# Cross-attention followed by a top-two routed LoRA gated feed-forward, with residuals

A Trainium2 kernel in raw Bass, and a series of changes to it. Each change is traced through the code, then its result is given.

The kernel handles eight batches of 128 rows in two phases, with one hand-written instruction stream per engine and counting semaphores as the only order between streams. In the attention phase the PE computes `scores`, `scoresT` and `pv` per batch and head while the vector engine takes maxima and normalises, the ACT exponentiates, and gpsimd makes the low halves of the split Q, K and weights and adds the residual. In the feed-forward phase each of `NC = 2` column blocks runs `NS = 18` stages: the PE's `stage` fills a `GU_BANK`, the ACT and the vector engine gate it into `hid`, `high_h` and `low_h` split it into one of `NH = 4` slots, and `down` consumes that slot `LAG = 3` stages later. Routing (`logits`, `choose`, `weigh`, `masks`) is threaded between these stages and, for the first block, also between the last `scoresT` calls. The eight PSUM banks are reused for many purposes, so most PE waits guard either data or the last reader of a bank.

## The inputs

The reference program's inputs, by name, type and shape:

~~~text
x: float32 [8, 128, 256]
ctx_2048: float32 [8, 128, 256]
L0_ffn_Wg: float32 [704, 256]
L0_ffn_Wu: float32 [704, 256]
L0_ffn_Wd: float32 [256, 704]
L0_ffn_Wr: float32 [8, 256]
L0_ffn_Ag: float32 [8, 16, 256]
L0_ffn_Bg: float32 [8, 704, 16]
L0_ffn_Au: float32 [8, 16, 256]
L0_ffn_Bu: float32 [8, 704, 16]
L0_ffn_Ad: float32 [8, 16, 704]
L0_ffn_Bd: float32 [8, 256, 16]
~~~

## The kernel

This version passes the check below. Parts that the changes do not touch are left out, as marked.

~~~python
from contextlib import ExitStack
import concourse.bass as bass
from concourse import mybir
F32 = mybir.dt.float32
F32R = mybir.dt.float32r
I32 = mybir.dt.int32
U32 = mybir.dt.uint32
ALU = mybir.AluOpType
ACT = mybir.ActivationFunctionType
AX = mybir.AxisListType
B, R, D = 8, 128, 256
H, HD = 8, 16
SCALE = float(HD) ** -0.5
F = 704
E, RANK = 8, 16
LORA = 2.0
EPS = 1e-5
NT = B * R
KD = D // 128
MT = (F + 127) // 128
TAIL = F - (MT - 1) * 128
C = 512
NC = NT // C
TC = C // 128
ORDER = [0, 2, 4, 6, 1, 3, 5, 7]
NQ = 3
NH = 4
LAG = 3
MAXROW = 96
RSQRT_SEED = 0x5F3759DF
RSQRT_STEPS = 12
PIECES = [("wr", KD * E), ("ag", KD * 128), ("au", KD * 128), ("wg", KD * MT * 128), ("wu", KD * (MT - 1) * 128),
          ("bg", MT * 128), ("bu", MT * 128), ("wd", MT * D), ("ad", MT * 128), ("bd", D)]
AT = {}
NW = 0
# ... lines 36 to 38 left out
WPARTS = 8
WP = NW // WPARTS
STACK_Q, STACK_K = (0, 0, 1), (0, 1, 0)
def parts_to(name):
    return -(-(AT[name] + dict(PIECES)[name]) // WP)
def xattn_lora_ffn_kernel(nc, x, ctx_in, ctxT, weights, sel, out):
# ... lines 45 to 48 left out
    scratch = nc.dram_tensor("scratch", [B, 4, R, D], F32, kind="Internal").ap()
    with ExitStack() as ctx:
        def sb(name, shape, dt=F32, to=None):
            return (to or ctx).enter_context(nc.sbuf_tensor(name, shape, dt))
        def sem(name):
            return ctx.enter_context(nc.semaphore(name))
        bank = [ctx.enter_context(nc.psum_tensor(f"bank{i}", [128, 512], F32)) for i in range(8)]
        S_BANK, ST_BANK, MAX_BANK, UZ_BANK = [bank[0], bank[1], bank[7]], bank[2:4], bank[4], bank[5:7]
        GU_BANK, O_BANK, D_BANK = [bank[0:2], bank[2:4]], bank[4:6], bank[6:8]
        LOGIT_BANK = [bank[4], bank[7]]
        Z_BANK = [[bank[0], bank[1]], [bank[3], bank[3]]]
        MASK_BANK = [[bank[4], bank[7], bank[4], bank[7]], [bank[3]] * 4]
# ... lines 61 to 80 left out
        Q = sb("Q", [128, NQ, H, D], F32R, to=att)
        K = sb("K", [128, NQ, H, D], F32R, to=att)
        V = sb("V", [128, 2, 2, H, 32], to=att)
        ones = sb("ones", [128, 2, 32], to=att)
        P = sb("P", [128, H, 2, D], to=att)
# ... lines 86 to 188 left out
        def W(part, name, at_col, n):
            a = AT[name] + at_col
            return (w_hi, w_lo)[part][:, a:a + n]
        PASSES = [(0, 0), (1, 0), (0, 1)]
        STAGES = [(m, kind) for m0 in range(0, MT, 2) for kind in range(3) for m in (m0, m0 + 1)]
        NS = len(STAGES)
        READ, CHOSEN, SELECTED = 2, 12, 18
# ... lines 196 to 207 left out
        def _(sp):
            def load(dst, src, g, done):
                b0, b1 = ((0, 1), (1, 2), (2, 4), (4, B))[g]
                sp.dma_start(dst[:, b0:b1, :], src[:, b0:b1, :]).then_inc(done[g], 16)
            def write_k(b):
                sp.wait_ge(lo_k, b + 1)
# ... lines 214 to 219 left out
            def stacks(b, buf, half0, halves, wrote, loaded):
# ... lines 221 to 223 left out
                elif b == 0:
                    sp.wait_ge(c_zero0k if buf is K else c_zero0q, 1)
                else:
                    sp.wait_ge(c_zero, 2 * b)
# ... lines 228 to 237 left out
            def stack_q(b):
                stacks(b, Q, 0, STACK_Q, wrote_q, q_loaded)
            def load_weights(w):
                if w >= 2:
                    sp.wait_ge(w_lo_done, w - 1)
# ... lines 243 to 265 left out
            sp.wait_ge(rows_loaded[0], 16)
            sp.dma_start(ct_sb[:, 2:B, :, :], tv[:, 2:B, :, :]).then_inc(s_ctxT[1], 16)
            load_weights(0)
            for b in range(B - 1):
                if b + NQ < B:
                    write_k(b + NQ)
                    write_q(b + NQ)
                    stack_k(b + NQ)
                    stack_q(b + NQ)
                load_weights(b + 1)
            for c in range(NC):
                for o in range(2):
                    n = 2 * c + o
                    sp.wait_ge(y_done, n + 1)
                    sp.dma_start(ov[:, TC * c + 2 * o:TC * c + 2 * o + 2, :],
                                 y_sb[:, n % 2, :].rearrange("p (t d) -> p t d", d=D)).then_inc(s_out[n % 2], 16)
            sp.wait_ge(s_out[0], 16 * NC)
            sp.wait_ge(s_out[1], 16 * NC)
        @block.gpsimd
        def _(pool):
            def zero(buf, n, done):
                pool.memset(buf[:, n, :, :].bitcast(U32), 0).then_inc(done, 1)
            def low_k(b):
                if b >= 2:
                    pool.wait_ge(wrote_k[b % 2], 16 * (b // 2))
                pool.wait_ge(hi_k, b + 1)
                pool.tensor_tensor(split[:, b % 2, 3, :], c_sb[:, b, :], split[:, b % 2, 2, :].bitcast(F32),
                                   ALU.subtract).then_inc(lo_k, 1)
            def low_q(b):
                if b >= 2:
                    pool.wait_ge(wrote_q[b % 2], 16 * (b // 2))
                pool.wait_ge(hi_q, b + 1)
                pool.tensor_tensor(split[:, b % 2, 1, :], qf[:, b % 2, :], split[:, b % 2, 0, :].bitcast(F32),
                                   ALU.subtract).then_inc(lo_q, 1)
            def values(b):
                r = b % 2
                pool.wait_ge(s_ctxT[min(b // 2, 1)], 16)
                if b == 0:
                    pool.wait_ge(c_vzero, 1)
                if b >= 2:
                    pool.wait_ge(uz_done, 2 * (b - 1))
                src = ct_sb[:, b, :, :].rearrange("p k (g t c) -> p k g t c", t=2, c=HD)
                dst = V[:, r, :, :, :].rearrange("p k (g t) c -> p k g t c", t=2)
                pool.tensor_copy(dst[:, :, :, 0, 0:16], src[:, :, :, 0, :])
                pool.tensor_copy(dst[:, :, :, 1, 16:32], src[:, :, :, 1, :]).then_inc(v_ready, 1)
            def residual(b):
                pool.wait_ge(at_done, b + 1)
                if b == 0:
                    pool.wait_ge(c_sel, 1)
                pool.tensor_tensor(x1[:, b, :], x_sb[:, b, :], at[:, b % 2, :], ALU.add).then_inc(x1_done, 1)
            def low_w(w):
                cols = slice(w * WP, (w + 1) * WP)
                pool.wait_ge(w_hi_done, w + 1)
                pool.tensor_tensor(w_lo[:, cols], w_raw[:, w % 2, :], w_hi[:, cols].bitcast(F32),
                                   ALU.subtract).then_inc(w_lo_done, 1)
            def widen(c):
                pool.wait_ge(r_step, SELECTED * c + SELECTED)
                if c >= 1:
                    pool.wait_ge(mask_ready, 4 * c)
                for i in (2, 3):
                    pool.tensor_scalar(wide_out(i), repeated(i), LORA, None, ALU.mult).then_inc(wide_rest, 1)
            zero(Q, 0, c_zero0q)
            pool.memset(ident[:, :], 0.0).then_inc(c_ident, 1)
# ... lines 329 to 346 left out
            values(0)
            low_k(3)
            low_q(3)
            for b in range(B):
                if 1 <= b and b + 3 < B:
                    low_k(b + 3)
                    low_q(b + 3)
                if b + 1 < B:
                    values(b + 1)
                if 1 <= b < B - 1:
                    residual(b - 1)
                    low_w(b - 1)
                if b == 6:
                    for e in range(E):
                        last = pool.memset(rev[:, :, e:e + 1], float(E - e))
                    last.then_inc(c_rev, 1)
            low_w(B - 2)
            widen(0)
            residual(B - 2)
            residual(B - 1)
            low_w(WPARTS - 1)
            widen(1)
        @block.scalar
        def _(act):
            def high_k(b):
                act.wait_ge(s_ctx[group(b)], 16)
                if b >= 2:
                    act.wait_ge(wrote_k[b % 2], 16 * (b // 2))
# ... lines 375 to 380 left out
            def high_w(w):
                act.wait_ge(s_w[w], 16)
                act.activation(w_hi[:, w * WP:(w + 1) * WP], w_raw[:, w % 2, :], ACT.Copy).then_inc(w_hi_done, 1)
            def max_rows(b):
                act.wait_ge(mt_ready, b + 1)
                if b >= 2:
                    act.wait_ge(rows_loaded[b % 2], 16 * (b // 2))
                act.activation(mx_rows[:, b % 2, :], MAX_BANK[0:16, 0:D], ACT.Copy).then_inc(mt_copied, 1)
                act.wait_ge(mt_copied, b + 1)
                if b >= NQ:
                    act.wait_ge(st_ready, H * (b - NQ + 1))
                act.dma_start(Q[MAXROW:MAXROW + 16, b % NQ, :, :].bitcast(F32),
                              mx_rows[:, b % 2, :].bitcast(F32).rearrange("p (a m) -> p a m", a=1).to_broadcast([16, H, D]))\
                    .then_inc(rows_loaded[b % 2], 16)
# ... lines 395 to 413 left out
            def exp_logits(c):
                act.wait_ge(r_step, SELECTED * c + READ)
                if c >= 1:
                    act.wait_ge(r_step, SELECTED * c)
                act.activation(pr[:, :, :], lg[:, :, :], ACT.Exp).then_inc(r_exp, 1)
            def high_z(c, k):
                act.wait_ge(z_masked, 4 * c + k + 1)
                act.activation(z_hi[:, c, k // 2, k % 2, :], z[:, k // 2, k % 2, :], ACT.Copy).then_inc(z_hi_done, 1)
            def copy_mask(c, k):
                act.wait_ge(mask_ready, 4 * c + 2 + k + 1)
                act.activation(weight_mask[:, c, k, :], MASK_BANK[c][2 + k][:, :], ACT.Copy).then_inc(mask_copied, 1)
            def gate(n):
                m, kind = STAGES[n % NS]
                p = TAIL if m == MT - 1 else 128
                act.wait_ge(gu_ready, n + 1)
                if n >= 2:
                    act.wait_ge(hid_done, n - 1)
                act.activation(silu[0:p, n % 2, :], GU_BANK[m % 2][0][0:p, :], ACT.Silu).then_inc(silu_done, 1)
# ... lines 432 to 438 left out
            def high_a(c, o):
# ... lines 440 to 443 left out
                half = slice(o * C // 2, (o + 1) * C // 2)
                act.activation(a_hi[:, half], low[:, 0, half], ACT.Copy).then_inc(a_hi_done, 1)
            high_k(0)
            high_k(1)
# ... lines 448 to 484 left out
            high_w(WPARTS - 1)
            gate(0)
            copy_mask(0, 0)
            high_z(0, 2)
            high_z(0, 3)
            high_h(0)
            gate(1)
            copy_mask(0, 1)
            for n in range(2, NC * NS):
                for step in (high_h, gate) if n in (NS, NC * NS - 1) else (gate, high_h):
                    step(n - (step is high_h))
                if n in (2, 4):
                    high_x(n // 2 + 1)
                if n == 5:
                    copy_logits(1)
                if n == 7:
                    exp_logits(1)
                if n in (12, 13):
                    copy_z(1, n - 12)
                if n == 15:
                    high_z(1, 0)
                    high_z(1, 1)
                if n == 16:
                    high_z(1, 2)
                    high_z(1, 3)
# ... lines 510 to 520 left out
        def _(pe):
            def scores(b, i):
                n, q, h = H * b + i, b % NQ, ORDER[i]
                if i == 0:
                    pe.wait_ge(k_loaded[q], 16 * len(STACK_K) * (b // NQ + 1))
                    pe.wait_ge(q_loaded[q], 16 * len(STACK_Q) * (b // NQ + 1))
                if n >= 3:
                    pe.wait_ge(max_done, n - 2)
                for mh in range(2):
                    mm = pe.matmul(S_BANK[n % 3][:, mh * D:(mh + 1) * D], Q[0:96, q, h, mh * 128:(mh + 1) * 128],
                                   K[0:96, q, h, :], start=True, stop=True)
                mm.then_inc(s_ready, 1)
            def scoresT(b, i):
                n, q, h = H * b + i, b % NQ, ORDER[i]
                if i == 0:
                    if b < NQ:
                        if b == 0:
                            pe.wait_ge(c_sel, 1)
                        else:
                            pe.wait_ge(s_sel[b], 16)
                    pe.wait_ge(rows_loaded[b % 2], 16 * (b // 2 + 1))
                if n >= 2:
                    pe.wait_ge(exp_done, n - 1)
                rows = MAXROW + 16
                for nh in range(2):
                    mm = pe.matmul(ST_BANK[n % 2][:, nh * D:(nh + 1) * D], K[0:rows, q, h, nh * 128:(nh + 1) * 128],
                                   Q[0:rows, q, h, :], start=True, stop=True)
                mm.then_inc(st_ready, 1)
            def max_rows(b):
                pe.wait_ge(mx_lo, b + 1)
                if b >= 1:
                    pe.wait_ge(mt_copied, b)
                if b == B - 1:
                    pe.wait_ge(xT_hi_done, 1)
                    pe.wait_ge(xT_lo_done, 1)
                for mh in range(2):
                    mm = pe.matmul(MAX_BANK[0:16, mh * 128:(mh + 1) * 128],
                                   mx_split[:, b % 2, mh, :, :].bitcast(F32).rearrange("p a h -> p (a h)"),
                                   ident[:, :], start=True, stop=True)
                mm.then_inc(mt_ready, 1)
            def pv(b, s, halves=(0, 1)):
                if halves[0] == 0:
                    pe.wait_ge(exp_done, H * b + 4 * (s + 1))
                uz = UZ_BANK[b % 2]
                if s == 0 and halves[0] == 0:
                    pe.wait_ge(v_ready, b + 1)
                    if b >= 2:
                        pe.wait_ge(at_done, b - 1)
                for nh in halves:
                    for p in range(4):
                        pe.matmul(uz[32 * p:32 * p + 32, 0:D], V[:, b % 2, nh, 2 * p + s, :], P[:, 4 * s + p, nh, :],
                                  start=(s == 0 and nh == 0), stop=(s == 1 and nh == 1), skip_group_check=True)
                    for p in range(4):
                        mm = pe.matmul(uz[32 * p:32 * p + 32, D:2 * D], ones[:, s, :], P[:, 4 * s + p, nh, :],
                                       start=False, stop=(s == 1 and nh == 1), skip_group_check=True)
                if halves[-1] == 1:
                    mm.then_inc(uz_done, 1)
            def turn_x(p):
                pe.wait_ge(xn_done, 2 * p + 2)
                if p == 0:
                    pe.wait_ge(mt_copied, B - 1)
                if p == 1:
                    pe.wait_ge(max_done, H * B)
                if p == 2:
                    pe.wait_ge(mask_copied, 2)
                if p == 3:
                    pe.wait_ge(xT_hi_done, p)
                    pe.wait_ge(xT_lo_done, p)
                for b in (2 * p, 2 * p + 1):
                    for k in range(KD):
                        mm = pe.transpose(turned(p)[:, b % 2, k, :], xn2[:, b % 4, k * 128:(k + 1) * 128], ident[:, :])
                mm.then_inc(xT_ready, 1)
            pe.wait_ge(c_ident, 2)
            pe.wait_ge(c_ones, 2)
            xT = (xT_hi, xT_lo)
            def logits(c):
                pe.wait_ge(xT_hi_done, 2 * c + 2)
                pe.wait_ge(xT_lo_done, 2 * c + 2)
                if c == 0:
                    pe.wait_ge(w_lo_done, parts_to("wr"))
                    pe.wait_ge(mt_copied, B)
                for i, (wp, xp) in enumerate(PASSES):
                    for k in range(KD):
                        mm = pe.matmul(LOGIT_BANK[c][0:E, :], W(wp, "wr", k * E, E), xT[xp][:, k, c * C:(c + 1) * C],
                                       start=(i == 0 and k == 0), stop=(i == 2 and k == KD - 1))
                mm.then_inc(lT_ready, 1)
            def turn_logits(c):
                pe.wait_ge(lT_copied, c + 1)
                for t in range(TC):
                    mm = pe.matmul(LOGIT_BANK[c][:, t * E:(t + 1) * E], lT[:, t * 128:(t + 1) * 128], ident[0:E, 0:E],
                                   start=True, stop=True)
                mm.then_inc(logits_ready, 1)
            def z_rows(c, j):
                if c == 0:
                    pe.wait_ge(w_lo_done, parts_to("au"))
                    pe.wait_ge(max_done, H * B)
                elif j == 0:
                    pe.wait_ge(hid_done, 12)
                else:
                    pe.wait_ge(z_copied, 2 * c + 1)
                for i, (wp, xp) in enumerate(PASSES):
                    for k in range(KD):
                        mm = pe.matmul(Z_BANK[c][j][:, :], W(wp, ("ag", "au")[j], k * 128, 128),
                                       xT[xp][:, k, c * C:(c + 1) * C], start=(i == 0 and k == 0),
                                       stop=(i == 2 and k == KD - 1))
                mm.then_inc(z_ready, 1)
            def masks(c, i):
                if c == 0:
                    if i == 0:
                        pe.wait_ge(r_step, READ)
                    if i >= 2:
                        pe.wait_ge(z_masked, 2 * (i - 1))
                else:
                    if i == 0:
                        pe.wait_ge(z_copied, 2 * c + 2)
                    if i in (1, 2):
                        pe.wait_ge(z_masked, 4 * c + 2 * i)
                    if i == 3:
                        pe.wait_ge(mask_copied, 2 * c + 1)
                if i < 2:
                    pe.wait_ge(wide_first, 2 * c + i + 1)
                else:
                    pe.wait_ge(wide_rest, 2 * c + i - 1)
                for t in range(TC):
                    mm = pe.transpose(MASK_BANK[c][i][:, t * 128:(t + 1) * 128],
                                      wide[:, i, t, :, :].rearrange("p e r -> p (e r)"), ident[:, :])
                mm.then_inc(mask_ready, 1)
            def stage(c, i):
                m, kind = STAGES[i]
                n = NS * c + i
                g, u = GU_BANK[m % 2]
                if n < 2:
                    if n == 0:
                        pe.wait_ge(z_copied, 2)
                        pe.wait_ge(w_lo_done, parts_to("wu"))
                    else:
                        pe.wait_ge(exp_done, H * B)
                else:
                    pe.wait_ge(hid_done, n - 1)
                if c >= 1 and i == 1:
                    pe.wait_ge(mask_copied, 2 * c + 2)
                if n == 2:
                    pe.wait_ge(w_lo_done, parts_to("bu"))
                if i == 2:
                    pe.wait_ge(z_hi_done, 4 * c + 2)
                    pe.wait_ge(z_lo_done, 4 * c + 2)
                if i == 4:
                    pe.wait_ge(z_hi_done, 4 * c + 4)
                    pe.wait_ge(z_lo_done, 4 * c + 4)
                tail = m == MT - 1
                if kind == 0:
                    for wp, xp in PASSES:
                        for k in range(KD):
                            rhs = xT[xp][:, k, c * C:(c + 1) * C]
                            first = (wp, xp, k) == (0, 0, 0)
                            mm = pe.matmul(g[:, :], W(wp, "wg", (k * MT + m) * 128, 128), rhs,
                                           start=first, stop=False, skip_group_check=True)
                            if not tail:
                                mm = pe.matmul(u[:, :], W(wp, "wu", (k * (MT - 1) + m) * 128, 128), rhs,
                                               start=first, stop=False, skip_group_check=True)
                else:
                    for j, (name, to) in enumerate((("bg", g), ("bu", g if tail else u))):
                        for wp, zp in PASSES:
                            mm = pe.matmul(to[:, :], W(wp, name, m * 128, 128), (z_hi, z_lo)[zp][:, c, kind - 1, j, :],
                                           start=False, stop=(kind == 2), skip_group_check=True)
                mm.then_inc(gu_ready, 1)
            def down(c, i):
                m, kind = STAGES[i]
                n = NS * c + i
                s = n % NH
                pe.wait_ge(h_hi_done, n + 1)
                pe.wait_ge(h_lo_done, n + 1)
                if i == 0:
                    if c == 0:
                        pe.wait_ge(mask_copied, 1)
                        pe.wait_ge(at_done, B)
                        pe.wait_ge(w_lo_done, WPARTS)
                    else:
                        pe.wait_ge(y_done, 2 * c)
                if c == 0 and (m, kind) == (0, 2):
                    pe.wait_ge(r_step, SELECTED + READ)
                if c >= 1 and m == 0 and kind > 0:
                    pe.wait_ge(low_done, 3 * (c - 1) + (1, 3)[kind - 1])
                passes = [(0, h_hi), (1, h_hi)] if m == MT - 1 else [(0, h_hi), (1, h_hi), (0, h_lo)]
                for j, (wp, h) in enumerate(passes):
                    if kind == 0:
                        for t in range(TC):
                            mm = pe.matmul(O_BANK[t // 2][:, (t % 2) * D:(t % 2 + 1) * D],
                                           h[:, s, t * 128:(t + 1) * 128], W(wp, "wd", m * D, D),
                                           start=(m == 0 and j == 0 and t % 2 == 0), stop=False, skip_group_check=True)
                    else:
                        mm = pe.matmul(D_BANK[kind - 1][:, :], W(wp, "ad", m * 128, 128), h[:, s, :],
                                       start=(m == 0 and j == 0), stop=(m == MT - 1 and j == len(passes) - 1))
                mm.then_inc(down_done, 1)
            def lora_out(c, o):
                pe.wait_ge(a_hi_done, 2 * c + o + 1)
                for wp, a in ((0, a_hi), (1, a_hi), (0, a_lo)):
                    if a is a_lo:
                        pe.wait_ge(a_lo_done, 2 * c + o + 1)
                    for t in (2 * o, 2 * o + 1):
                        mm = pe.matmul(O_BANK[o][:, (t % 2) * D:(t % 2 + 1) * D], a[:, t * 128:(t + 1) * 128],
                                       W(wp, "bd", 0, D), start=False, stop=True, skip_group_check=True)
                mm.then_inc(o_ready, 1)
            for i in range(H):
                scores(0, i)
            max_rows(0)
            for i in range(H):
                scores(1, i)
            for i in range(H):
                if i == 5:
                    pv(0, 0, (0,))
                scoresT(0, i)
                if i == 3:
                    max_rows(1)
                if i >= 5:
                    scores(2, i - 5)
            scores(2, 3)
            pv(0, 0, (1,))
            for b in range(1, B - 1):
                scoresT(b, 0)
                scores(b + 1, 4)
                scoresT(b, 1)
                scores(b + 1, 5)
                pv(b - 1, 1, (0,))
                if b == 6:
                    turn_x(0)
                scoresT(b, 2)
                scores(b + 1, 6)
                scoresT(b, 3)
                scores(b + 1, 7)
                pv(b - 1, 1, (1,))
                scoresT(b, 4)
                scoresT(b, 5)
                max_rows(b + 1)
                pv(b, 0, (0,))
                for i in (6, 7):
                    scoresT(b, i)
                    if b + 2 < B:
                        scores(b + 2, i - 6)
                if b + 2 < B:
                    scores(b + 2, 2)
                pv(b, 0, (1,))
                if b + 2 < B:
                    scores(b + 2, 3)
            b = B - 1
            turn_x(1)
            for i in range(H):
                scoresT(b, i)
                if i == 1:
                    pv(b - 1, 1, (0,))
                    logits(0)
                    pv(b - 1, 1, (1,))
                if i == 2:
                    turn_logits(0)
                if i == 3:
                    z_rows(0, 0)
                if i == 5:
                    z_rows(0, 1)
                    pv(b, 0)
            masks(0, 0)
            masks(0, 1)
            pv(b, 1)
            for i in range(NS):
                stage(0, i)
                if i == 0:
                    masks(0, 2)
                if i == 1:
                    masks(0, 3)
                if i in (2, 4):
                    turn_x(i // 2 + 1)
                if i == 5:
                    logits(1)
                if i == 6:
                    turn_logits(1)
                if i in (12, 13):
                    z_rows(1, i - 12)
                if i == 14:
                    masks(1, 0)
                if i == 17:
                    masks(1, 2)
                if i >= LAG:
                    down(0, i - LAG)
                if i == 15:
                    masks(1, 1)
            for i in range(NS):
                stage(1, i)
                if i == 0:
                    masks(1, 3)
                    for j in range(NS - LAG, NS):
                        down(0, j)
                if i == 3:
                    lora_out(0, 0)
                    lora_out(0, 1)
                if i == 4:
                    down(1, 0)
                if i >= 4:
                    down(1, i - LAG)
            for i in range(NS - LAG, NS):
                down(1, i)
            lora_out(1, 0)
            lora_out(1, 1)
        @block.vector
        def _(dve):
            def low_x(p):
                dve.wait_ge(xT_hi_done, p + 1)
                dve.tensor_tensor(pair(xT_lo, p), turned(p), pair(xT_hi, p).bitcast(F32), ALU.subtract)\
                    .then_inc(xT_lo_done, 1)
            def rsqrt_steps(which, b0, b1, done, before):
                cols = slice(b0, b1)
                v, t, y = nr_v[:, cols], nr_t[:, cols], rstd[:, which, cols]
                steps = [lambda: dve.tensor_scalar(v, mv[:, which, cols, 1], EPS, None, ALU.add),
                         lambda: dve.tensor_scalar(y.bitcast(U32), v.bitcast(U32), 1, None, ALU.logical_shift_right),
                         lambda: dve.tensor_scalar(y.bitcast(I32), y.bitcast(I32), -1, RSQRT_SEED, ALU.mult, ALU.add)]
                for _ in range(3):
                    steps += [lambda: dve.scalar_tensor_tensor(out=t, in0=y, scalar=-0.5, in1=y, op0=ALU.mult, op1=ALU.mult),
                              lambda: dve.tensor_tensor(t, t, v, ALU.mult),
                              lambda: dve.scalar_tensor_tensor(out=y, in0=t, scalar=1.5, in1=y, op0=ALU.add, op1=ALU.mult)]
                assert len(steps) == RSQRT_STEPS
                for n, step in enumerate(steps):
                    if n:
                        dve.wait_ge(done, before + n)
                    step().then_inc(done, 1)
                    yield
                dve.wait_ge(done, before + RSQRT_STEPS)
                yield
            def go_on(steps, n):
                for _ in range(n):
                    next(steps, None)
            def rsqrt(which, b0, b1, done, before):
                for _ in rsqrt_steps(which, b0, b1, done, before):
                    pass
                return before + RSQRT_STEPS
            def normalise(b):
                if b >= 4:
                    dve.wait_ge(xT_ready, (b - 4) // 2 + 1)
                dve.tensor_scalar(xn2[:, b % 4, :], x1[:, b, :], mv[:, 1, b, 0:1], rstd[:, 1, b:b + 1],
                                  ALU.subtract, ALU.mult).then_inc(xn_done, 1)
            def ln1_stats(b):
                dve.wait_ge(s_x[group(b)], 16)
# ... lines 860 to 862 left out
            def q_full(b):
                if b >= 2:
                    dve.wait_ge(lo_q, b - 1)
                dve.tensor_scalar(qf[:, b % 2, :], x_sb[:, b, :], mv[:, 0, b, 0:1], rstd[:, 0, b:b + 1],
                                  ALU.subtract, ALU.mult).then_inc(qf_ready, 1)
            def maxima(b, i):
                n = H * b + i
# ... lines 870 to 872 left out
                dve.tensor_reduce(mx[:, b % 2, :, ORDER[i]], S_BANK[n % 3][:, :].rearrange("p (a n) -> p a n", a=2),
                                  AX.X, ALU.max).then_inc(max_done, 1)
            def max_split(b):
                r = b % 2
                dve.wait_ge(max_done, H * (b + 1))
                if b >= 2:
                    dve.wait_ge(mt_ready, b - 1)
                dve.tensor_copy(mx_split[:, r, :, 0, :], mx[:, r, :, :]).then_inc(mx_hi, 1)
                dve.wait_ge(mx_hi, b + 1)
                dve.tensor_tensor(mx_split[:, r, :, 1, :], mx[:, r, :, :], mx_split[:, r, :, 0, :].bitcast(F32),
                                  ALU.subtract).then_inc(mx_lo, 1)
            def norm(b):
                dve.wait_ge(uz_done, 2 * (b + 1))
                if b == B - 1:
                    dve.wait_ge(at_done, b)
                dve.reciprocal(rz[:, :], UZ_BANK[b % 2][:, D:2 * D]).then_inc(rz_done, 1)
                dve.wait_ge(rz_done, b + 1)
                if b >= 2:
                    dve.wait_ge(x1_done, b - 1)
                dve.tensor_tensor(at[:, b % 2, :], UZ_BANK[b % 2][:, 0:D], rz[:, :], ALU.mult).then_inc(at_done, 1)
            def ln2_stats(b):
                dve.wait_ge(x1_done, b + 1)
                dve.bn_stats(stats[:, 1, b, :], x1[:, b, :]).then_inc(ln2_stat, 1)
                dve.wait_ge(ln2_stat, 2 * b + 1)
                dve.bn_aggr(mv[:, 1, b, :], stats[:, 1, b, :]).then_inc(ln2_stat, 1)
            step = [0]
            def done(ins):
                step[0] += 1
                ins.then_inc(r_step, 1)
                dve.wait_ge(r_step, step[0])
            def col(i):
                return mcol[:, i, :].rearrange("p (t a) -> p t a", a=1).to_broadcast([128, TC, E])
            def choose(c):
                dve.wait_ge(logits_ready, c + 1)
                if c == 0:
                    dve.wait_ge(c_rev, 1)
                else:
                    dve.wait_ge(wide_rest, 2 * c)
                    dve.wait_ge(r_exp, c)
                lgt = LOGIT_BANK[c][:, 0:TC * E].rearrange("p (t e) -> p t e", e=E)
                done(dve.tensor_reduce(mcol[:, 0, :], lgt, AX.X, ALU.max))
                done(dve.tensor_tensor(lg[:, :, :], lgt, col(0), ALU.subtract))
                assert step[0] == SELECTED * c + READ
                done(dve.scalar_tensor_tensor(out=tmp[:, :, :], in0=lg[:, :, :], scalar=0.0, in1=rev[:, :, :],
                                              op0=ALU.is_ge, op1=ALU.mult))
                done(dve.tensor_reduce(mcol[:, 1, :], tmp[:, :, :], AX.X, ALU.max))
                done(dve.tensor_tensor(sels[:, 0, :, :], rev[:, :, :], col(1), ALU.is_equal))
                done(dve.scalar_tensor_tensor(out=lg2[:, :, :], in0=sels[:, 0, :, :], scalar=-3e38, in1=lg[:, :, :],
                                              op0=ALU.mult, op1=ALU.add))
                done(dve.tensor_reduce(mcol[:, 2, :], lg2[:, :, :], AX.X, ALU.max))
                done(dve.tensor_tensor(tmp[:, :, :], lg2[:, :, :], col(2), ALU.is_ge))
                done(dve.tensor_tensor(tmp[:, :, :], tmp[:, :, :], rev[:, :, :], ALU.mult))
                done(dve.tensor_reduce(mcol[:, 3, :], tmp[:, :, :], AX.X, ALU.max))
                done(dve.tensor_tensor(second[:, :, :], rev[:, :, :], col(3), ALU.is_equal))
                done(dve.tensor_tensor(sels[:, 1, :, :], second[:, :, :], sels[:, 0, :, :], ALU.subtract))
                assert step[0] == SELECTED * c + CHOSEN
                if c >= 1:
                    dve.wait_ge(mask_ready, 4 * c)
                for i in range(2):
                    dve.tensor_scalar(wide_out(i), repeated(i), LORA, None, ALU.mult).then_inc(wide_first, 1)
            def weigh(c):
                dve.wait_ge(r_exp, c + 1)
                done(dve.tensor_reduce(mcol[:, 4, :], pr[:, :, :], AX.X, ALU.add))
                done(dve.reciprocal(mcol[:, 5, :], mcol[:, 4, :]))
                done(dve.tensor_tensor(pr[:, :, :], pr[:, :, :], col(5), ALU.mult))
                done(dve.tensor_tensor(sels[:, 2, :, :], pr[:, :, :], sels[:, 0, :, :], ALU.mult))
                done(dve.tensor_tensor(sels[:, 3, :, :], pr[:, :, :], second[:, :, :], ALU.mult))
                done(dve.tensor_copy(mcol[:, 0, :], mcol[:, 5, :]))
                assert step[0] == SELECTED * (c + 1)
            def mask_z(c, d):
                dve.wait_ge(mask_ready, 4 * c + d + 1)
                dve.wait_ge(z_copied, 2 * c + 2)
                if c >= 1:
                    dve.wait_ge(z_hi_done, 4 * c)
                    dve.wait_ge(z_lo_done, 4 * c)
                for j in range(2):
                    dve.tensor_tensor(z[:, d, j, :], z_raw[:, j, :], MASK_BANK[c][d][:, :], ALU.mult).then_inc(z_masked, 1)
            def low_z(c, d):
                for j in range(2):
                    dve.wait_ge(z_hi_done, 4 * c + 2 * d + j + 1)
                    dve.tensor_tensor(z_lo[:, c, d, j, :], z[:, d, j, :], z_hi[:, c, d, j, :].bitcast(F32),
                                      ALU.subtract).then_inc(z_lo_done, 1)
            def gate(n):
                m, kind = STAGES[n % NS]
                tail = m == MT - 1
                p = TAIL if tail else 128
                dve.wait_ge(silu_done, n + 1)
                if n >= 3:
                    dve.wait_ge(h_hi_done, n - 2)
                    dve.wait_ge(h_lo_done, n - 2)
                up = GU_BANK[m % 2][0][64:128, :] if tail else GU_BANK[m % 2][1][:, :]
                dve.tensor_tensor(hid[0:p, n % 3, :], silu[0:p, n % 2, :], up, ALU.mult).then_inc(hid_done, 1)
            def low_h(n):
                m, kind = STAGES[n % NS]
                tail = m == MT - 1
                p = TAIL if tail else 128
                dve.wait_ge(h_hi_done, n + 1)
                dve.wait_ge(hid_done, n + 1)
                to = h_hi[64:128, n % NH, :] if tail else h_lo[:, n % NH, :]
                dve.tensor_tensor(to, hid[0:p, n % 3, :], h_hi[0:p, n % NH, :].bitcast(F32),
                                  ALU.subtract).then_inc(h_lo_done, 1)
            def down_rows0(c):
                dve.wait_ge(down_done, NS * c + NS - 2)
                dve.wait_ge(mask_copied, 2 * c + 2)
                if c >= 1:
                    dve.wait_ge(a_hi_done, 2 * c)
                dve.tensor_tensor(low[:, 0, :], D_BANK[0][:, :], weight_mask[:, c, 0, :], ALU.mult).then_inc(low_done, 1)
            def down_rows1(c, o):
                dve.wait_ge(down_done, NS * (c + 1))
                half = slice(o * C // 2, (o + 1) * C // 2)
                dve.tensor_tensor(low[:, 1, half], D_BANK[1][:, half], weight_mask[:, c, 1, half], ALU.mult)\
                    .then_inc(low_done, 1)
                dve.wait_ge(low_done, 3 * c + o + 2)
                dve.tensor_tensor(low[:, 0, half], low[:, 0, half], low[:, 1, half], ALU.add).then_inc(low_sum, 1)
            def low_a(c, o):
                half = slice(o * C // 2, (o + 1) * C // 2)
# ... lines 989 to 991 left out
                dve.tensor_tensor(a_lo[:, half], low[:, 0, half], a_hi[:, half].bitcast(F32), ALU.subtract)\
                    .then_inc(a_lo_done, 1)
            def final(c, o):
                dve.wait_ge(o_ready, 2 * c + o + 1)
                if c >= 1:
                    dve.wait_ge(s_out[o], 16 * c)
                b = TC * c + 2 * o
                dve.tensor_tensor(y_sb[:, o, :], x1[:, b:b + 2, :].rearrange("p b d -> p (b d)"), O_BANK[o][:, :],
                                  ALU.add).then_inc(y_done, 1)
            dve.memset(K[:, 0, :, :].bitcast(U32), 0).then_inc(c_zero0k, 1)
            ln1_stats(0)
# ... lines 1003 to 1026 left out
            for b in range(1, B - 1):
                if b == 5:
                    dve.wait_ge(ln2_stat, 8)
                ln2 = rsqrt_steps(1, 0, 4, ln2_step, 0) if b == 5 else iter(())
                for i in range(3, H):
# ... lines 1032 to 1038 left out
                if b == 6:
                    normalise(2)
                    normalise(3)
                go_on(ln2, 1)
                if b + 2 < B:
                    for i in range(3):
                        maxima(b + 2, i)
                        go_on(ln2, 1)
                ln2_stats(b - 1)
                if b + 5 < B:
                    q_full(b + 5)
                if b == 5:
                    go_on(ln2, RSQRT_STEPS)
                    normalise(0)
                    normalise(1)
            low_x(1)
            choose(0)
            weigh(0)
            norm(B - 2)
            mask_z(0, 0)
            mask_z(0, 1)
            norm(B - 1)
            low_z(0, 0)
            gate(0)
            ln2_stats(B - 2)
            ln2_stats(B - 1)
            low_z(0, 1)
            dve.wait_ge(ln2_stat, 2 * B)
            ln2 = rsqrt_steps(1, 4, B, ln2_step, RSQRT_STEPS)
            go_on(ln2, 2)
            low_h(0)
            go_on(ln2, 2)
            gate(1)
            go_on(ln2, RSQRT_STEPS)
            for b in range(4, B):
                normalise(b)
            for n in range(2, NC * NS):
                if n in (NS, NC * NS - 1):
                    low_h(n - 1)
                gate(n)
                if n == NS + 3:
                    final(0, 0)
                    final(0, 1)
                if n in (14, 15):
                    mask_z(1, n - 14)
                if n not in (NS, NC * NS - 1):
                    low_h(n - 1)
                if n in (2, 4):
                    low_x(n // 2 + 1)
                if n == 6:
                    choose(1)
                if n == 8:
                    weigh(1)
                if n == NS:
                    down_rows0(0)
                if n in (16, 18):
                    low_z(1, n // 2 - 8)
                if n == NS:
                    down_rows1(0, 0)
                    down_rows1(0, 1)
                if n == NS + 1:
                    low_a(0, 0)
                    low_a(0, 1)
# ... lines 1102 to 1109 left out
_OUTS = [((8, 128, 256), "float32")]
def kernel(**inputs):
# ... lines 1112 to 1149 left out
    args = [nc.dram_tensor(n, v.shape, _mybir.dt.from_np(v.dtype), kind="ExternalInput").ap() for n, v in arrays.items()]
    for i, (shape, dtype) in enumerate(_OUTS):
        args.append(nc.dram_tensor(f"out_{i}", shape, _mybir.dt.from_np(_np.dtype(dtype)), kind="ExternalOutput").ap())
# ... lines 1153 to 1156 left out
~~~

## The check

Each version is built for the chip and then run in the instruction-level simulator with its race detector on. The run must end, and the outputs must be finite and agree with the reference within bounds. A version can fail by a data race (a PSUM bank conflict among them), a semaphore race, a deadlock, NaN or inf, wrong values, a read of memory that it has not written, or a refusal by the build. The simulator fills memory that was never written with NaN and refuses most reads of bytes that still belong to an earlier tile.

## Change 1, to the kernel above

~~~diff
--- before.py
+++ after.py
@@ -353,16 +353,14 @@
                     low_q(b + 3)
                 if b + 1 < B:
                     values(b + 1)
-                if 1 <= b < B - 1:
+                if b >= 1:
                     residual(b - 1)
                     low_w(b - 1)
                 if b == 6:
                     for e in range(E):
                         last = pool.memset(rev[:, :, e:e + 1], float(E - e))
                     last.then_inc(c_rev, 1)
-            low_w(B - 2)
             widen(0)
-            residual(B - 2)
             residual(B - 1)
             low_w(WPARTS - 1)
             widen(1)
@@ -883,8 +881,6 @@
                                   ALU.subtract).then_inc(mx_lo, 1)
             def norm(b):
                 dve.wait_ge(uz_done, 2 * (b + 1))
-                if b == B - 1:
-                    dve.wait_ge(at_done, b)
                 dve.reciprocal(rz[:, :], UZ_BANK[b % 2][:, D:2 * D]).then_inc(rz_done, 1)
                 dve.wait_ge(rz_done, b + 1)
                 if b >= 2:
@@ -896,13 +892,15 @@
                 dve.wait_ge(ln2_stat, 2 * b + 1)
                 dve.bn_aggr(mv[:, 1, b, :], stats[:, 1, b, :]).then_inc(ln2_stat, 1)
             step = [0]
-            def done(ins):
+            def done(ins, beside=None):
                 step[0] += 1
                 ins.then_inc(r_step, 1)
+                if beside is not None:
+                    go_on(beside, 1)
                 dve.wait_ge(r_step, step[0])
             def col(i):
                 return mcol[:, i, :].rearrange("p (t a) -> p t a", a=1).to_broadcast([128, TC, E])
-            def choose(c):
+            def choose(c, beside=None):
                 dve.wait_ge(logits_ready, c + 1)
                 if c == 0:
                     dve.wait_ge(c_rev, 1)
@@ -910,21 +908,21 @@
                     dve.wait_ge(wide_rest, 2 * c)
                     dve.wait_ge(r_exp, c)
                 lgt = LOGIT_BANK[c][:, 0:TC * E].rearrange("p (t e) -> p t e", e=E)
-                done(dve.tensor_reduce(mcol[:, 0, :], lgt, AX.X, ALU.max))
-                done(dve.tensor_tensor(lg[:, :, :], lgt, col(0), ALU.subtract))
+                done(dve.tensor_reduce(mcol[:, 0, :], lgt, AX.X, ALU.max), beside)
+                done(dve.tensor_tensor(lg[:, :, :], lgt, col(0), ALU.subtract), beside)
                 assert step[0] == SELECTED * c + READ
                 done(dve.scalar_tensor_tensor(out=tmp[:, :, :], in0=lg[:, :, :], scalar=0.0, in1=rev[:, :, :],
-                                              op0=ALU.is_ge, op1=ALU.mult))
-                done(dve.tensor_reduce(mcol[:, 1, :], tmp[:, :, :], AX.X, ALU.max))
-                done(dve.tensor_tensor(sels[:, 0, :, :], rev[:, :, :], col(1), ALU.is_equal))
+                                              op0=ALU.is_ge, op1=ALU.mult), beside)
+                done(dve.tensor_reduce(mcol[:, 1, :], tmp[:, :, :], AX.X, ALU.max), beside)
+                done(dve.tensor_tensor(sels[:, 0, :, :], rev[:, :, :], col(1), ALU.is_equal), beside)
                 done(dve.scalar_tensor_tensor(out=lg2[:, :, :], in0=sels[:, 0, :, :], scalar=-3e38, in1=lg[:, :, :],
-                                              op0=ALU.mult, op1=ALU.add))
-                done(dve.tensor_reduce(mcol[:, 2, :], lg2[:, :, :], AX.X, ALU.max))
-                done(dve.tensor_tensor(tmp[:, :, :], lg2[:, :, :], col(2), ALU.is_ge))
-                done(dve.tensor_tensor(tmp[:, :, :], tmp[:, :, :], rev[:, :, :], ALU.mult))
-                done(dve.tensor_reduce(mcol[:, 3, :], tmp[:, :, :], AX.X, ALU.max))
-                done(dve.tensor_tensor(second[:, :, :], rev[:, :, :], col(3), ALU.is_equal))
-                done(dve.tensor_tensor(sels[:, 1, :, :], second[:, :, :], sels[:, 0, :, :], ALU.subtract))
+                                              op0=ALU.mult, op1=ALU.add), beside)
+                done(dve.tensor_reduce(mcol[:, 2, :], lg2[:, :, :], AX.X, ALU.max), beside)
+                done(dve.tensor_tensor(tmp[:, :, :], lg2[:, :, :], col(2), ALU.is_ge), beside)
+                done(dve.tensor_tensor(tmp[:, :, :], tmp[:, :, :], rev[:, :, :], ALU.mult), beside)
+                done(dve.tensor_reduce(mcol[:, 3, :], tmp[:, :, :], AX.X, ALU.max), beside)
+                done(dve.tensor_tensor(second[:, :, :], rev[:, :, :], col(3), ALU.is_equal), beside)
+                done(dve.tensor_tensor(sels[:, 1, :, :], second[:, :, :], sels[:, 0, :, :], ALU.subtract), beside)
                 assert step[0] == SELECTED * c + CHOSEN
                 if c >= 1:
                     dve.wait_ge(mask_ready, 4 * c)
@@ -1052,26 +1050,30 @@
                     normalise(0)
                     normalise(1)
             low_x(1)
-            choose(0)
+            norm(B - 2)
+            ln2_stats(B - 2)
+            dve.wait_ge(ln2_stat, 2 * (B - 1))
+            ln2 = rsqrt_steps(1, 4, B - 1, ln2_step, RSQRT_STEPS)
+            choose(0, ln2)
+            go_on(ln2, 1)
             weigh(0)
-            norm(B - 2)
+            for b in range(4, B - 1):
+                normalise(b)
             mask_z(0, 0)
             mask_z(0, 1)
             norm(B - 1)
             low_z(0, 0)
             gate(0)
-            ln2_stats(B - 2)
             ln2_stats(B - 1)
             low_z(0, 1)
             dve.wait_ge(ln2_stat, 2 * B)
-            ln2 = rsqrt_steps(1, 4, B, ln2_step, RSQRT_STEPS)
+            ln2 = rsqrt_steps(1, B - 1, B, ln2_step, 2 * RSQRT_STEPS)
             go_on(ln2, 2)
             low_h(0)
             go_on(ln2, 2)
             gate(1)
             go_on(ln2, RSQRT_STEPS)
-            for b in range(4, B):
-                normalise(b)
+            normalise(B - 1)
             for n in range(2, NC * NS):
                 if n in (NS, NC * NS - 1):
                     low_h(n - 1)
~~~

The change moves `norm(B - 2)` and `residual(B - 2)` earlier, the latter ahead of `low_w(B - 2)`, interleaves a shorter `rsqrt_steps` with `choose(0)`, treats batch `B - 1` separately, and drops `norm`'s wait on `at_done`. Two things are to be checked: whether `norm(B - 1)` overwrites `rz` only after `norm(B - 2)` has read it, and whether `x1_done` can reach `B - 1` before `choose(0)` runs.

`norm(6)`'s multiply reads `rz` and raises `at_done` to 7. `residual(6)` opens with `pool.wait_ge(at_done, b + 1)`, also 7, and raises `x1_done` to 7. The vector engine's next call, `ln2_stats(B - 2)`, opens with `dve.wait_ge(x1_done, b + 1)`, again 7. `norm(B - 1)` stands behind that wait in the same stream, so its `reciprocal` into `rz` follows the read, and the dropped wait is implied.

`residual(6)` now runs in gpsimd's loop at `b = 7`, ahead of `widen(0)`, whose `r_step` of 18 only `weigh(0)` completes. It needs `norm(6)`, hence `uz_done` 14 from `pv(6, 1)`. On the PE that call's second half follows `logits(0)`, whose `xT_lo_done` of 2 comes from `low_x(1)`, ahead of `norm(6)`. This chain never passes through `choose(0)`, so `x1_done` reaches 7.

`choose(0)` makes 12 `done` calls, each issuing one of `RSQRT_STEPS = 12` steps. `go_on(ln2, 1)` then takes the closing wait on `ln2_step` at 24, before `normalise(4)`.

Verdict: it passes the check.

Result: the version passed the check.

## Change 2, on top of change 1

This one passes the check and is taken as given; later changes start from it.

~~~diff
--- before.py
+++ after.py
@@ -491,11 +491,11 @@
             for n in range(2, NC * NS):
                 for step in (high_h, gate) if n in (NS, NC * NS - 1) else (gate, high_h):
                     step(n - (step is high_h))
-                if n in (2, 4):
+                if n in (3, 5):
                     high_x(n // 2 + 1)
-                if n == 5:
+                if n == 6:
                     copy_logits(1)
-                if n == 7:
+                if n == 8:
                     exp_logits(1)
                 if n in (12, 13):
                     copy_z(1, n - 12)
@@ -765,9 +765,8 @@
             for i in range(H):
                 scoresT(b, i)
                 if i == 1:
-                    pv(b - 1, 1, (0,))
+                    pv(b - 1, 1)
                     logits(0)
-                    pv(b - 1, 1, (1,))
                 if i == 2:
                     turn_logits(0)
                 if i == 3:
@@ -804,8 +803,10 @@
                 stage(1, i)
                 if i == 0:
                     masks(1, 3)
-                    for j in range(NS - LAG, NS):
-                        down(0, j)
+                    down(0, NS - 3)
+                    down(0, NS - 2)
+                if i == 1:
+                    down(0, NS - 1)
                 if i == 3:
                     lora_out(0, 0)
                     lora_out(0, 1)
@@ -1064,15 +1065,12 @@
             norm(B - 1)
             low_z(0, 0)
             gate(0)
+            low_z(0, 1)
+            low_h(0)
+            gate(1)
             ln2_stats(B - 1)
-            low_z(0, 1)
             dve.wait_ge(ln2_stat, 2 * B)
-            ln2 = rsqrt_steps(1, B - 1, B, ln2_step, 2 * RSQRT_STEPS)
-            go_on(ln2, 2)
-            low_h(0)
-            go_on(ln2, 2)
-            gate(1)
-            go_on(ln2, RSQRT_STEPS)
+            rsqrt(1, B - 1, B, ln2_step, 2 * RSQRT_STEPS)
             normalise(B - 1)
             for n in range(2, NC * NS):
                 if n in (NS, NC * NS - 1):
@@ -1085,11 +1083,11 @@
                     mask_z(1, n - 14)
                 if n not in (NS, NC * NS - 1):
                     low_h(n - 1)
-                if n in (2, 4):
+                if n in (3, 5):
                     low_x(n // 2 + 1)
-                if n == 6:
+                if n == 7:
                     choose(1)
-                if n == 8:
+                if n == 9:
                     weigh(1)
                 if n == NS:
                     down_rows0(0)
~~~

## Change 3, on top of change 2

~~~diff
--- before.py
+++ after.py
@@ -767,15 +767,16 @@
                 if i == 1:
                     pv(b - 1, 1)
                     logits(0)
-                if i == 2:
+                if i == 3:
                     turn_logits(0)
-                if i == 3:
                     z_rows(0, 0)
                 if i == 5:
                     z_rows(0, 1)
-                    pv(b, 0)
+                if i == 6:
+                    pv(b, 0, (0,))
             masks(0, 0)
             masks(0, 1)
+            pv(b, 0, (1,))
             pv(b, 1)
             for i in range(NS):
                 stage(0, i)
@@ -783,11 +784,11 @@
                     masks(0, 2)
                 if i == 1:
                     masks(0, 3)
-                if i in (2, 4):
-                    turn_x(i // 2 + 1)
-                if i == 5:
+                if i in (3, 6):
+                    turn_x(i // 3 + 1)
+                if i == 7:
                     logits(1)
-                if i == 6:
+                if i == 8:
                     turn_logits(1)
                 if i in (12, 13):
                     z_rows(1, i - 12)
@@ -803,10 +804,8 @@
                 stage(1, i)
                 if i == 0:
                     masks(1, 3)
-                    down(0, NS - 3)
-                    down(0, NS - 2)
-                if i == 1:
-                    down(0, NS - 1)
+                    for j in range(NS - LAG, NS):
+                        down(0, j)
                 if i == 3:
                     lora_out(0, 0)
                     lora_out(0, 1)
@@ -901,7 +900,7 @@
                 dve.wait_ge(r_step, step[0])
             def col(i):
                 return mcol[:, i, :].rearrange("p (t a) -> p t a", a=1).to_broadcast([128, TC, E])
-            def choose(c, beside=None):
+            def read_logits(c, beside=None):
                 dve.wait_ge(logits_ready, c + 1)
                 if c == 0:
                     dve.wait_ge(c_rev, 1)
@@ -912,6 +911,7 @@
                 done(dve.tensor_reduce(mcol[:, 0, :], lgt, AX.X, ALU.max), beside)
                 done(dve.tensor_tensor(lg[:, :, :], lgt, col(0), ALU.subtract), beside)
                 assert step[0] == SELECTED * c + READ
+            def choose(c, beside=None):
                 done(dve.scalar_tensor_tensor(out=tmp[:, :, :], in0=lg[:, :, :], scalar=0.0, in1=rev[:, :, :],
                                               op0=ALU.is_ge, op1=ALU.mult), beside)
                 done(dve.tensor_reduce(mcol[:, 1, :], tmp[:, :, :], AX.X, ALU.max), beside)
@@ -1055,6 +1055,7 @@
             ln2_stats(B - 2)
             dve.wait_ge(ln2_stat, 2 * (B - 1))
             ln2 = rsqrt_steps(1, 4, B - 1, ln2_step, RSQRT_STEPS)
+            read_logits(0, ln2)
             choose(0, ln2)
             go_on(ln2, 1)
             weigh(0)
@@ -1070,8 +1071,7 @@
             gate(1)
             ln2_stats(B - 1)
             dve.wait_ge(ln2_stat, 2 * B)
-            rsqrt(1, B - 1, B, ln2_step, 2 * RSQRT_STEPS)
-            normalise(B - 1)
+            ln2 = rsqrt_steps(1, B - 1, B, ln2_step, 2 * RSQRT_STEPS)
             for n in range(2, NC * NS):
                 if n in (NS, NC * NS - 1):
                     low_h(n - 1)
@@ -1081,13 +1081,20 @@
                     final(0, 1)
                 if n in (14, 15):
                     mask_z(1, n - 14)
+                if n in (2, 3):
+                    go_on(ln2, 4)
                 if n not in (NS, NC * NS - 1):
                     low_h(n - 1)
+                if n == 4:
+                    go_on(ln2, RSQRT_STEPS)
+                    normalise(B - 1)
                 if n in (3, 5):
                     low_x(n // 2 + 1)
                 if n == 7:
+                    read_logits(1)
+                if n == 12:
                     choose(1)
-                if n == 9:
+                if n == 13:
                     weigh(1)
                 if n == NS:
                     down_rows0(0)
~~~

The change delays `turn_x`, `logits(1)` and `turn_logits(1)`, splits `read_logits` from `choose`, spreads the last `rsqrt_steps` over the gate loop, and places masks between the `pv(b, 0)` halves. Two things are to be checked: whether `xn_done` can reach 8 while the PE waits in `turn_x(3)`, and whether `r_step` can reach `SELECTED + READ` while the PE waits in `down(0, 4)`.

`turn_x(3)`, now at `i == 6`, follows `stage(0, 6)` and waits for `xn_done` at 8. `normalise(B - 1)` stands at `n == 4`, behind `gate(4)` and `low_h(3)`, which `stage(0, 4)` and `stage(0, 3)` feed, and its own wait is `xT_ready` at 2 from `turn_x(1)`. The 12 `rsqrt_steps` are issued as 4, 4 and the rest at `n` of 2, 3 and 4. All of that PE work is earlier, so `xn_done` reaches 8.

`STAGES[4]` is `(0, 2)`, so `down(0, 4)`, issued at `i = 7`, waits on `pe.wait_ge(r_step, SELECTED + READ)`, 20. The first column block leaves `r_step` at 2 + 10 + 6 = 18. The next two increments belong to `read_logits(1)` at `n == 7`, which opens with `dve.wait_ge(logits_ready, c + 1)`, 2. The second `logits_ready` is raised by `turn_logits(1)`, which the diff places at `i == 8`, behind `down(0, 4)` in the PE's stream.

The PE therefore holds `turn_logits(1)` back until `r_step` moves from 18 to 20, and the vector engine holds `r_step` at 18 until `turn_logits(1)` runs. The circle is closed: the kernel deadlocks.

Verdict: it deadlocks.

Result: the version deadlocked.

~~~text
DeadlockException: Deadlock detected!
simulate(): machine quiescent with 39 timeline(s) still parked — deadlock:
  core 0 I-1854: parked on DeviceAcquire { device: Engine { engine: PE, component: WAIT_STAGE }, role: OTHER, parts: DeviceParts { mask: 65535, mode: 0 } }
  core 0 I-1854: parked on SemWait { wait: SyncWait { sync_type: semaphore, id: 172, ant_name: Some("r_step"), wait_mode: sem_ge_imm, wait_value: Some(20), wait_reg: None }, receive_overhead_ns: 29 }
  core 0 I-1855: parked on DeviceAcquire { device: Engine { engine: PE, component: WAIT_STAGE }, role: OTHER, parts: DeviceParts { mask: 65535, mode: 0 } }
  core 0 I-1856: parked on DeviceAcquire { device: Engine { engine: PE, component: WAIT_STAGE }, role: OTHER, parts: DeviceParts { mask: 65535, mode: 0 } }
[cut]
~~~

## Change 4, on top of change 2

~~~diff
--- before.py
+++ after.py
@@ -773,9 +773,11 @@
                     z_rows(0, 0)
                 if i == 5:
                     z_rows(0, 1)
-                    pv(b, 0)
+                if i == 6:
+                    pv(b, 0, (0,))
             masks(0, 0)
             masks(0, 1)
+            pv(b, 0, (1,))
             pv(b, 1)
             for i in range(NS):
                 stage(0, i)
@@ -783,11 +785,11 @@
                     masks(0, 2)
                 if i == 1:
                     masks(0, 3)
-                if i in (2, 4):
+                if i in (3, 5):
                     turn_x(i // 2 + 1)
-                if i == 5:
+                if i == 6:
                     logits(1)
-                if i == 6:
+                if i == 7:
                     turn_logits(1)
                 if i in (12, 13):
                     z_rows(1, i - 12)
@@ -803,10 +805,8 @@
                 stage(1, i)
                 if i == 0:
                     masks(1, 3)
-                    down(0, NS - 3)
-                    down(0, NS - 2)
-                if i == 1:
-                    down(0, NS - 1)
+                    for j in range(NS - LAG, NS):
+                        down(0, j)
                 if i == 3:
                     lora_out(0, 0)
                     lora_out(0, 1)
@@ -901,7 +901,7 @@
                 dve.wait_ge(r_step, step[0])
             def col(i):
                 return mcol[:, i, :].rearrange("p (t a) -> p t a", a=1).to_broadcast([128, TC, E])
-            def choose(c, beside=None):
+            def read_logits(c, beside=None):
                 dve.wait_ge(logits_ready, c + 1)
                 if c == 0:
                     dve.wait_ge(c_rev, 1)
@@ -912,6 +912,7 @@
                 done(dve.tensor_reduce(mcol[:, 0, :], lgt, AX.X, ALU.max), beside)
                 done(dve.tensor_tensor(lg[:, :, :], lgt, col(0), ALU.subtract), beside)
                 assert step[0] == SELECTED * c + READ
+            def choose(c, beside=None):
                 done(dve.scalar_tensor_tensor(out=tmp[:, :, :], in0=lg[:, :, :], scalar=0.0, in1=rev[:, :, :],
                                               op0=ALU.is_ge, op1=ALU.mult), beside)
                 done(dve.tensor_reduce(mcol[:, 1, :], tmp[:, :, :], AX.X, ALU.max), beside)
@@ -1055,6 +1056,7 @@
             ln2_stats(B - 2)
             dve.wait_ge(ln2_stat, 2 * (B - 1))
             ln2 = rsqrt_steps(1, 4, B - 1, ln2_step, RSQRT_STEPS)
+            read_logits(0, ln2)
             choose(0, ln2)
             go_on(ln2, 1)
             weigh(0)
@@ -1070,8 +1072,7 @@
             gate(1)
             ln2_stats(B - 1)
             dve.wait_ge(ln2_stat, 2 * B)
-            rsqrt(1, B - 1, B, ln2_step, 2 * RSQRT_STEPS)
-            normalise(B - 1)
+            ln2 = rsqrt_steps(1, B - 1, B, ln2_step, 2 * RSQRT_STEPS)
             for n in range(2, NC * NS):
                 if n in (NS, NC * NS - 1):
                     low_h(n - 1)
@@ -1081,13 +1082,20 @@
                     final(0, 1)
                 if n in (14, 15):
                     mask_z(1, n - 14)
+                if n in (2, 3):
+                    go_on(ln2, 4)
                 if n not in (NS, NC * NS - 1):
                     low_h(n - 1)
+                if n == 4:
+                    go_on(ln2, RSQRT_STEPS)
+                    normalise(B - 1)
                 if n in (3, 5):
                     low_x(n // 2 + 1)
                 if n == 7:
+                    read_logits(1)
+                if n == 12:
                     choose(1)
-                if n == 9:
+                if n == 13:
                     weigh(1)
                 if n == NS:
                     down_rows0(0)
~~~

The change delays `turn_x`, `logits(1)` and `turn_logits(1)` by one stage, splits `read_logits` from a later `choose(1)`, spreads the last `rsqrt_steps` over the gate loop, and places masks between the `pv(b, 0)` halves. Two things are to be checked: whether `r_step` can reach `SELECTED + READ` while `down(0, 4)` waits, and whether `normalise(B - 1)` can finish while `turn_x(3)` waits.

`down(0, 4)` has `(m, kind) == (0, 2)`, is issued at `i = 7` and waits for `r_step` at 20. In that trip `turn_logits(1)` is printed above `if i >= LAG:`, so the second `logits_ready` is on its way first. `read_logits(1)` at `n == 7` supplies counts 19 and 20. It stands behind `gate(7)`, fed by `stage(0, 7)`, and `low_h(6)`, whose slot 2 was consumed by `down(0, 2)` at trip 5. The PE has issued all of these, so 20 arrives. `choose(1)` at `n == 12` comes before `masks(1, 0)` behind `stage(0, 14)`, the first wait for `wide_first` at 3.

`turn_x(3)`, at `i = 5`, waits for `xn_done` at 8. The vector engine issues 4 steps at `n = 2`, 4 at `n = 3`, and at `n == 4` the last 4 plus the wait on `ln2_step` at 36, then `normalise(B - 1)`. In front of it are `gate(4)`, fed by `stage(0, 4)`, and `low_x(2)` at `n = 3`, fed by `turn_x(2)` at `i = 3`. Both precede `turn_x(3)` on the PE, so `normalise(B - 1)` finishes.

Verdict: it passes the check.

Result: the version passed the check.
